# A change to a kernel

A Trainium2 kernel in raw Bass. Each change is traced through the code before it is run; then its result is given, and at the end why.

## The inputs

From the reference program:

~~~python
kernel_name = 'mk_sandwich_d1_jaxref_r4_b998a3'
~~~

The reference program's inputs, by name, type and shape:

~~~text
L0_attn_x: float32 [2, 2048, 256]
L0_attn_in_proj_W: float32 [2048, 256]
L0_attn_in_proj_b: float32 [2048]
L0_attn_conv_w: float32 [512, 4]
L0_attn_conv_b: float32 [512]
L0_attn_dyn_W: float32 [96, 512]
L0_attn_dyn_b: float32 [96]
L0_attn_dt_c: float32 [32]
L0_attn_selB_W: float32 [64, 512]
L0_attn_selC_W: float32 [64, 512]
L0_attn_seldt_W: float32 [32, 512]
L0_attn_beta_W: float32 [32, 512]
L0_attn_beta_b: float32 [32]
L0_attn_rg_W: float32 [32, 512]
L0_attn_rg_b: float32 [32]
L0_attn_ug_W: float32 [32, 512]
L0_attn_ug_b: float32 [32]
L0_attn_Q_W: float32 [1024, 512]
L0_attn_out_W: float32 [256, 512]
L0_attn_D: float32 [512]
L0_attn_rms_w: float32 [256]
L0_attn_gn_w: float32 [512]
L0_attn_gn_b: float32 [512]
L0_ffn_Wr: float32 [256, 8]
L0_ffn_W1: float32 [8, 256, 1024]
L0_ffn_b1: float32 [8, 1024]
L0_ffn_W2: float32 [8, 1024, 256]
L0_ffn_b2: float32 [8, 256]
~~~

## The kernel

This version passes the check below. Parts that the changes do not touch are left out, as marked.

~~~python
from contextlib import ExitStack
import concourse.bass as bass
from concourse import mybir
F32 = mybir.dt.float32
U32 = mybir.dt.uint32
ALU = mybir.AluOpType
ACT = mybir.ActivationFunctionType
AX = mybir.AxisListType
P = 128
B, S, DM, DI, H, HD = 2, 2048, 256, 512, 32, 16
L = S // P
KM, KI = DM // P, DI // P
NCH = S // 512
NSM = 11
E, FF = 8, 1024
FT = FF // P
NV = KI * NCH
NF = NCH * 2 * FT
KR1, KR2, WR = 3, 5, 4
US, UH = 4, 10
UNITS = [17 + 19 * i // 8 for i in range(L + 1)]
C_CW, C_CB, C_BV, C_BZ, C_D, C_GW, C_GB, C_RMS = 0, 16, 20, 24, 28, 32, 36, 40
NCOL = 42
def build(nc, x, wv, wz, wk, wq, wsm, wo, cols, bk_row, bsm_row, dtc_row, rope, ident_d, group_d,
          wr, w1, b1, w2, b2, out):
    with ExitStack() as ctx:
        def sb(name, shape, dt=F32):
            return ctx.enter_context(nc.sbuf_tensor(name, shape, dt))
        def sem(name):
            return ctx.enter_context(nc.semaphore(name))
# ... lines 31 to 50 left out
        kap_d = nc.dram_tensor("kap_d", (L, P, 2 * DI), F32).ap()
        x1_d = nc.dram_tensor("x1_d", (P, L, DM), F32).ap()
        ps = ctx.enter_context(nc.psum_tensor("ps", [P, 8, 512], F32))
        def k_ring(slot):
            return kz[:, slot * 1024:(slot + 1) * 1024].rearrange("p (i n) -> p i n", i=2)
        def k1(i):
            return k_ring(i % KR1)
        def k2_slot(j):
            return (0, 2, 1, 3, 4)[j % KR2]
        def k2(j):
            return k_ring(k2_slot(j))
        y_tok = kz[:, 5120:13312].rearrange("p (j n) -> p j n", j=L)
# ... lines 63 to 68 left out
        VB = 19 * P
        vbuf = [v.rearrange("p (j c) -> p j c", c=P) for v in
                (work[:, 0:VB], work[:, VB:2 * VB], work[:, 2 * VB:3 * VB], kz[:, 0:VB])]
        NORD = (3, 0, 1, 2)
# ... lines 73 to 82 left out
        wq_s = wshare[:, 0:4096].rearrange("p (k i n) -> p k i n", k=KI, i=2)
        cf = coef[:].rearrange("p (q j h) -> p q j h", q=11, j=L)
        G_, H_, RHO, CV, CVS = 0, 4, 8, 9, 10
        PSt = work[:, 0:3072].rearrange("p (a c n) -> p a c n", a=2, c=3)
        tmp = work[:, 3072:7680]
        NB, NS = 16, P // 16
        mt = work[:, 0:3072].rearrange("p (o i m) -> p o i m", o=2, i=3)
        mts = work[:, 0:3072].rearrange("p (o i q s) -> p o i q s", o=2, i=3, s=NS)
        starts = tmp[:, 3072:4096].rearrange("p (o m) -> p o m", o=2)
        firsts = tmp[:, 4096:4288].rearrange("p (m q) -> p m q", m=3)
        st6 = small[:, 0:96].rearrange("p (j s) -> p j s", s=6)
        mv = small[:, 96:128].rearrange("p (j s) -> p j s", s=2)
# ... lines 95 to 112 left out
        xr_loaded = sem("xr_loaded")
        wa_loaded = sem("wa_loaded")
        wq_loaded = sem("wq_loaded")
        wk_loaded = sem("wk_loaded")
        eb_loaded = sem("eb_loaded")
        w_loaded = [sem(f"w_loaded{r}") for r in range(WR)]
        k_stored = [sem(f"k_stored{r}") for r in range(KR1)]
        k_loaded = [sem(f"k_loaded{r}") for r in range(KR2)]
        x1_ready = sem("x1_ready")
        gn_ready = sem("gn_ready")
        yn_ready = sem("yn_ready")
        xl_ready = sem("xl_ready")
        xl_loaded = sem("xl_loaded")
        pool_ready = sem("pool_ready")
        ln_ready = sem("ln_ready")
        rn_ready = sem("rn_ready")
        fin_ln = sem("fin_ln")
        fn_ready = sem("fn_ready")
        x1_stored = sem("x1_stored")
        x1_loaded = sem("x1_loaded")
        k_ready = sem("k_ready")
        x_ready = sem("x_ready")
        z1_ready = sem("z1_ready")
        sum_ready = sem("sum_ready")
        out_stored = sem("out_stored")
        xc_ready = sem("xc_ready")
        xt_ready = sem("xt_ready")
        xt_done = sem("xt_done")
        xt_copied = sem("xt_copied")
        v_ready = sem("v_ready")
        v_done = sem("v_done")
        conv_done = sem("conv_done")
        u_ready = sem("u_ready")
        sm_ready = sem("sm_ready")
        sm_done = sem("sm_done")
        hd_vec = sem("hd_vec")
        hd_act = sem("hd_act")
        sp_ready = sem("sp_ready")
        st_vec = sem("st_vec")
        st_act = sem("st_act")
        rope_loaded = sem("rope_loaded")
        kq_ready = sem("kq_ready")
        kq_used = sem("kq_used")
        kb_ready = sem("kb_ready")
        ut_ready = sem("ut_ready")
        ut_used = sem("ut_used")
        end_ready = sem("end_ready")
        end_turned = sem("end_turned")
        mt_ready = sem("mt_ready")
# ... lines 162 to 194 left out
        def szb(i):
            o = (2048, 2560, 0, 512)[i % 4]
            return work[:, o:o + 512]
        def y2(n):
            return work[:, 3072 + (n % 2) * 2048:3072 + (n % 2 + 1) * 2048].rearrange("p (g t) -> p g t", g=KI)
        def k_bank(b, i):
            return 2 if b == 0 and i % 2 else 0
        def u_bank(b, i):
            return (2 if b > 0 and i < L else 4) + i % 2
        def hbuf(i):
            return hid[:, (i % 4) * 512:(i % 4 + 1) * 512]
        def k_stored_count(b, i):
            return 16 * (b * len(range(i % KR1, L - 3, KR1)) + i // KR1 + 1)
        def k_loaded_count(b, j):
            per = len([q for q in range(3, L) if q % KR2 == j % KR2])
            return 16 * (b * per + len([q for q in range(3, j + 1) if q % KR2 == j % KR2]))
        def HS(n):
            return work[:, n * 512:(n + 1) * 512].rearrange("p (j h) -> p j h", j=L)
        block = ctx.enter_context(nc.Block())
        @block.sync
        def _(sp):
            def load(dst, src):
                sp.dma_start(dst, src).then_inc(consts_loaded, 16)
            def load_x(b):
                if b > 0:
                    sp.wait_ge(y2_ready, b * NV)
                for q in range(4):
                    sp.dma_start(x_in[:, 4 * q:4 * q + 4], x[b].rearrange("(c j) d -> c j d", j=L)[:, 4 * q:4 * q + 4]
                                 ).then_inc(x_loaded[q], 16)
            def load_wa(b):
                if b > 0:
                    sp.wait_ge(kq_ready, b * 2 * L)
                sp.dma_start(wv_s, wv.rearrange("(k p) n -> p k n", p=P)).then_inc(wa_loaded, 16)
                sp.dma_start(wsm_s, wsm.rearrange("(k p) n -> p k n", p=P)).then_inc(wa_loaded, 16)
                sp.dma_start(wk_s, wk.rearrange("(k p) i n -> p k i n", p=P)).then_inc(wk_loaded, 16)
            def load_rope(b):
                sp.wait_ge(conv_done, b * NV + NV)
                sp.dma_start(HS(14), rope[:]).then_inc(rope_loaded, 16)
            def choose_experts(b):
                sp.wait_ge(idx_ready, b + 1)
                chosen = []
                for e in range(2):
                    ex = sp.value_load(idx[0:1, e:e + 1], min_val=0, max_val=E - 1)
                    chosen.append(ex)
                    sp.dma_start(b1_s[:, e], b1[bass.ds(ex, 1)].rearrange("e p f -> p (e f)")
                                 ).then_inc(eb_loaded, 16)
                    sp.dma_start(b2_s[:, e], b2[bass.ds(ex, 1)].to_broadcast([P, DM])).then_inc(eb_loaded, 16)
                return chosen
            def load_pairs(b, chosen, first, last):
                for p in range(first, last):
                    if p >= WR:
                        sp.wait_ge(d_done, b * NF + 2 * (p - WR) + 2)
                    f = 2 * (p % FT)
                    ex, f = chosen[f // FT], f % FT
                    sp.dma_start(w1_r[p % WR], w1[bass.ds(ex, 1)].rearrange("e (k p) n -> p (e k) n", p=P)
                                 [:, :, f * P:(f + 2) * P]).then_inc(w_loaded[p % WR], 16)
                    sp.dma_start(w2_r[p % WR], w2[bass.ds(ex, 1)].rearrange("e (f p) n -> p (e f) n", p=P)
                                 [:, f:f + 2, :]).then_inc(w_loaded[p % WR], 16)
            def pairs_for(units):
                return min(max((units - 1) // 2 + WR, WR), NF // 2)
# ... lines 255 to 265 left out
            for b in range(B):
# ... lines 267 to 291 left out
                for j in range(3, L):
                    if b > 0 and j == 5:
                        sp.wait_ge(out_ready, b)
                        sp.dma_start(out[b - 1].rearrange("(c j) d -> c j d", j=L), x1_back).then_inc(out_stored, 16)
# ... lines 296 to 302 left out
                    sp.dma_start(kz[:, slot * 1024:(slot + 1) * 1024], kap_d[j]).then_inc(k_loaded[j % KR2], 16)
                sp.wait_ge(kq_used, 2 * L * b + 2 * L)
                sp.dma_start(x_re, x[b].rearrange("(c j) d -> c j d", j=L)).then_inc(xr_loaded, 16)
            chosen = choose_experts(B - 1)
# ... lines 307 to 311 left out
        def _(pe):
            mm, tr = nc.tensor.matmul, nc.tensor.transpose
            def normed_x(b):
                for j in range(L):
                    pe.wait_ge(xc_ready, b * L + j + 1)
                    if j >= 2:
                        pe.wait_ge(xt_done, b * L + j - 1)
                        pe.wait_ge(xt_copied, b * L + j - 1)
                    elif b > 0 and j == 0:
                        pe.wait_ge(wbc_ready, b)
                    for k in range(KM):
                        t = tr(ps[:, 4 + 2 * k + j % 2, 0:P], x_c[:, j, k * P:(k + 1) * P], ident[:])
                    t.then_inc(xt_ready, 1)
            def values(b):
                pe.wait_ge(wa_loaded, b * 32 + 32)
                pe.wait_ge(xt_done, b * L + L)
                pe.wait_ge(xt_copied, b * L + L)
                for i in range(KI * NCH):
                    n, g = NORD[i // KI], i % KI
                    if i >= 4:
                        pe.wait_ge(v_done, b * NV + i - 3)
                    for k in range(KM):
                        t = mm(ps[:, i % 4, :], wv_s[:, k, g * P:(g + 1) * P], xnT[:, k, n * 512:(n + 1) * 512],
                               start=(k == 0), stop=(k == KM - 1))
                    t.then_inc(v_ready, 1)
            def head_projections(b):
                for j in range(L):
                    pe.wait_ge(u_ready, b * NV + KI * (j // 4 + 1))
                    if j >= 4:
                        pe.wait_ge(sm_done, b * L + j - 3)
                    for k in range(KI):
                        t = mm(ps[:, 4 + j % 4, 0:NSM * H], uT3[:, k, j * P:(j + 1) * P], wsm_s[:, k, :],
                               start=(k == 0), stop=(k == KI - 1))
                    t.then_inc(sm_ready, 1)
            def token_u(b, i, j):
                if i >= 2:
                    pe.wait_ge(ut_used, 2 * L * b + i - 1)
                if i == L:
                    pe.wait_ge(mt_ready, b * 2 + 2)
                for g in range(KI):
                    t = tr(ps[:, u_bank(b, i), g * P:(g + 1) * P], uT3[:, g, j * P:(j + 1) * P], ident[:])
                t.then_inc(ut_ready, 1)
            def key(b, i):
                j = L - 1 - i
                pe.wait_ge(kb_ready, b * L + i + 1)
                for c in range(2):
                    for k in range(KM):
                        t = mm(ps[:, k_bank(b, i) + c, :], xnT[:, k, j * P:(j + 1) * P], wk_s[:, k, c, :],
                               start=False, stop=(k == KM - 1), skip_group_check=True)
                t.then_inc(kq_ready, 1)
            def keys(b):
                for i in range(L):
                    if i > 0:
                        token_u(b, i, L - 1 - i)
                        key(b, i)
                    elif b > 0:
                        experts(b - 1, 0, UNITS[0])
                    if b > 0:
                        experts(b - 1, UNITS[i], UNITS[i + 1])
            def turn_ends(b):
                pe.wait_ge(kq_used, 2 * L * b + L)
                pe.wait_ge(ut_used, 2 * L * b + L)
                for o in range(2):
                    pe.wait_ge(end_ready, b * 2 + o + 1)
                    if o:
                        pe.wait_ge(mt_ready, b * 2 + 1)
                    for c in range(3):
                        for g in range(KI):
                            t = tr(ps[:, (3 * o + c) % 4, g * P:(g + 1) * P],
                                   tmp[:, 1536 * o + c * 512 + g * P:1536 * o + c * 512 + (g + 1) * P], ident[:])
                    t.then_inc(end_turned, 1)
            def turn_starts(b):
                pe.wait_ge(scan_done, b + 1)
                for o in range(2):
                    for g in range(KI):
                        t = tr(ps[:, 6 + o, g * P:(g + 1) * P], starts[:, o, g * P:(g + 1) * P], ident[:])
                t.then_inc(start_ready, 1)
            def turn_y(b, j):
                pe.wait_ge(kq_used, 2 * L * b + L + j + 1)
                if j >= 2:
                    pe.wait_ge(yt_done, b * L + j - 1)
                else:
                    pe.wait_ge(start_used, b + 1)
                for g in range(KI):
                    for i in range(2):
                        t = mm(ps[:, 6 + j % 2, g * P:(g + 1) * P], k2(j)[:, i, g * P:(g + 1) * P], ident[:],
                               start=(i == 0), stop=(i == 1))
                t.then_inc(yt_ready, 1)
            def queries(b):
                pe.wait_ge(wq_loaded, b * 16 + 16)
                pe.wait_ge(mt_ready, b * 2 + 2)
                token_u(b, L, 0)
                for j in range(L):
                    if j + 1 < L:
                        token_u(b, L + j + 1, j + 1)
                    if j >= 2:
                        pe.wait_ge(kq_used, 2 * L * b + L + j - 1)
                    for c in range(2):
                        for k in range(KI):
                            t = mm(ps[:, 2 * (j % 2) + c, :], uT3[:, k, j * P:(j + 1) * P], wq_s[:, k, c, :],
                                   start=(k == 0), stop=(k == KI - 1))
                    t.then_inc(kq_ready, 1)
                    if j == 0:
                        turn_starts(b)
                    if j >= 2:
                        turn_y(b, j - 2)
                for c in range(2):
                    gate_tile(b, 2 * c)
                    gate_tile(b, 2 * c + 1)
                    turn_y(b, L - 2 + c)
            def gate_tile(b, i):
                n, g = i // KI, i % KI
                if i < 4:
                    pe.wait_ge(kq_used, 2 * L * b + 2 * L - 1 + i // 2)
                else:
                    pe.wait_ge(sz_ready, b * NV + i - 3)
                for k in range(KM):
                    t = mm(ps[:, i % 4, :], wz_s[:, k, g * P:(g + 1) * P],
                           xnT[:, k, n * 512:(n + 1) * 512], start=(k == 0), stop=(k == KM - 1))
                t.then_inc(z_ready, 1)
            def group_sums(b):
                pe.wait_ge(yt_done, b * L + L)
                pe.wait_ge(gq_ready, b + 1)
                mm(ps[:, 6, 0:8], group[:], gq.rearrange("p g s -> p (g s)"),
                   start=True, stop=True).then_inc(gsum_ready, 1)
            def gates_and_output(b):
                pe.wait_ge(ut_used, 2 * L * b + 2 * L)
                for n in range(NCH):
                    if n + 1 < NCH:
                        for g in range(KI):
# ... lines 442 to 466 left out
            def router(b):
                pe.wait_ge(pooled_ready, b + 1)
                for k in range(KM):
                    t = mm(ps[0:1, 6, 0:E], pooled[:, k:k + 1], wr_s[:, k, :], start=(k == 0), stop=(k == KM - 1))
                t.then_inc(logit_ready, 1)
                pe.wait_ge(wrow_ready, b + 1)
                mm(ps[:, 7, 0:2], onerow[:], wrow[:, 0:2], start=True, stop=True).then_inc(wb_ready, 1)
            def experts(b, first, last):
                def up(i):
                    f = i % (2 * FT)
                    p, r, n = i // 2, i // 2 % WR, i // (2 * FT)
                    if i == 0:
                        pe.wait_ge(eb_loaded, b * 64 + 64)
                    pe.wait_ge(w_loaded[r], 32 * (b * (NF // 2 // WR) + p // WR + 1))
                    if i >= 2:
                        pe.wait_ge(h_done, b * NF + i - 1)
                    for k in range(KM):
                        t = mm(ps[:, 4 + i % 2, :], w1_r[r][:, k, (f % 2) * P:(f % 2 + 1) * P],
                               x2T[:, k, n * 512:(n + 1) * 512], start=(k == 0), stop=(k == KM - 1))
                    t.then_inc(h_ready, 1)
                def down(i):
                    f = i % (2 * FT)
                    p, r, n = i // 2, i // 2 % WR, i // (2 * FT)
                    pe.wait_ge(h_done, b * NF + i + 1)
                    pe.wait_ge(w2s_ready, b * (NF // 2) + p + 1)
                    if f == 0 and n > 0:
                        pe.wait_ge(f_used, b * NCH + n)
                    for q in range(4):
                        t = mm(ps[:, 6 + q // 2, (q % 2) * DM:(q % 2 + 1) * DM], hbuf(i)[:, q * P:(q + 1) * P],
                               w2_r[r][:, f % 2, :], start=(f == 0 and q % 2 == 0), stop=(f == 2 * FT - 1),
                               skip_group_check=True)
                    t.then_inc(d_done, 1)
# ... lines 499 to 506 left out
            for b in range(B):
# ... lines 508 to 512 left out
                if b > 0:
                    token_u(b, 0, L - 1)
                pe.wait_ge(sm_done, b * L + L)
                if b == 0:
                    token_u(b, 0, L - 1)
                keys(b)
                turn_ends(b)
# ... lines 520 to 529 left out
        def _(act):
            n_chain = [0]
            af = nc.scalar.activation
            def link(ins):
                n_chain[0] += 1
                ins.then_inc(act_chain, 1)
                act.wait_ge(act_chain, n_chain[0])
            def root(b, k, dst, src, eps):
                act.wait_ge(st_vec, b * 5 + k)
                af(dst, src, ACT.Sqrt, bias=eps).then_inc(st_act, 1)
            def normed_x(b):
                root(b, 1, t1, mv[:, :, 1], eps5)
                root(b, 2, t1, t0, eps6)
                for j in range(L):
                    act.wait_ge(xt_ready, b * L + j + 1)
                    af(xnT[:, 0, j * P:(j + 1) * P], ps[:, 4 + j % 2, 0:P], ACT.Copy,
                       scale=col[:, C_RMS:C_RMS + 1]).then_inc(xt_done, 1)
            def key_bias(b, i):
                ahead = 2 if b == 0 else 1
                if i >= ahead:
                    act.wait_ge(kq_used, 2 * L * b + i + 1 - ahead)
                else:
                    act.wait_ge(v_done, b * NV + NV)
                o = k_bank(b, i)
                af(ps[:, o:o + 2, :], bk_s[:].rearrange("p (i n) -> p i n", i=2), ACT.Copy).then_inc(kb_ready, 1)
# ... lines 555 to 569 left out
            def fixed_steps():
                link(af(sp_t, dtc_s[:], ACT.Abs))
                link(af(sp_t, sp_t, ACT.Exp, scale=-1.0))
                af(sp_t, sp_t, ACT.Ln, bias=one_c).then_inc(sp_ready, 1)
# ... lines 574 to 617 left out
            def silu(b, i):
                act.wait_ge(z_ready, b * NV + i + 1)
                if i == 2:
                    act.wait_ge(kq_used, 2 * L * b + 2 * L)
                if i >= 4:
                    act.wait_ge(y2_ready, b * NV + i - 3)
                g = i % KI
                af(szb(i), ps[:, i % 4, :], ACT.Silu, bias=col[:, C_BZ + g:C_BZ + g + 1]).then_inc(sz_ready, 1)
# ... lines 626 to 644 left out
            def router(b):
                act.wait_ge(idx_ready, b + 1)
                af(wrow[:, 2:3], wrow[:, 3:4], ACT.Exp).then_inc(st_act, 1)
            def experts(b, first, last):
                def evict(n):
                    act.wait_ge(d_done, b * NF + (n + 1) * 2 * FT)
                    for q in range(2):
                        t = af(r_tok[:, 4 * n + 2 * q:4 * n + 2 * q + 2, :],
                               ps[:, 6 + q, :].rearrange("p (j d) -> p j d", j=2), ACT.Copy)
                    t.then_inc(f_used, 1)
                for i in range(first, last):
# ... lines 656 to 666 left out
                    af(hbuf(i), ps[:, 4 + i % 2, :], ACT.Gelu, bias=b1_s[:, f // FT, f % FT:f % FT + 1]
                       ).then_inc(h_done, 1)
                    if f == 0 and n > 0:
                        evict(n - 1)
                if last == NF:
                    evict(NCH - 1)
            def last_root(b):
                act.wait_ge(fin_vec, b + 1)
                af(t1, mv[:, :, 1], ACT.Sqrt, bias=eps5).then_inc(fin_act, 1)
                act.wait_ge(fin_ln, b + 1)
                for j in range(L):
                    af(r_tok[:, j], r_tok[:, j], ACT.Identity, scale=rs2[:, j:j + 1], bias=nb[:, j:j + 1]
                       ).then_inc(fn_ready, 1)
# ... lines 680 to 682 left out
            for b in range(B):
# ... lines 684 to 686 left out
                if b > 0:
                    experts(b - 1, UH, UNITS[0])
                    for i in range(L):
                        experts(b - 1, UNITS[i], UNITS[i] + 1)
                        if i + 1 < L:
                            key_bias(b, i + 1)
                        experts(b - 1, UNITS[i] + 1, UNITS[i + 1])
                else:
                    for i in range(2, L):
                        key_bias(b, i)
                passes(b)
                gates_and_norms(b)
                router(b)
            experts(B - 1, 0, NF)
            last_root(B - 1)
        @block.gpsimd
        def _(pool):
            Z = tmp[:, 3072:4096].rearrange("p (a n) -> p a n", a=2)
            for b in range(B):
                for i in range(1, L - 1):
                    pool.wait_ge(z1_ready, b * (L - 1) + i)
                    pool.wait_ge(x_ready, b * (L - 1) + i + 1)
                    if i >= 2:
                        pool.wait_ge(sum_ready, b * (L - 2) + i - 1)
                    nc.gpsimd.tensor_tensor(PSt[:, :, 2], PSt[:, :, 2], Z, ALU.add).then_inc(sum_ready, 1)
        @block.vector
        def _(dve):
            n_chain = [0]
            v = nc.vector
            def link(ins):
                n_chain[0] += 1
                ins.then_inc(vec_chain, 1)
                dve.wait_ge(vec_chain, n_chain[0])
            tt, tsc = v.tensor_tensor, v.tensor_scalar
            def stt(o, a, s1, c, op0, op1):
                return v.scalar_tensor_tensor(out=o, in0=a, scalar=s1, in1=c, op0=op0, op1=op1)
            MUL, ADD, SUB, MAX = ALU.mult, ALU.add, ALU.subtract, ALU.max
            def after(n):
                dve.wait_ge(vec_chain, n)
            def mark(ins):
                n_chain[0] += 1
                ins.then_inc(vec_chain, 1)
                return n_chain[0]
            def stats(j, src):
                return mark(v.bn_stats(st6[:, j, :], src))
            def moments(seen):
                mean, var = mv[:, :, 0], mv[:, :, 1]
                after(seen)
                a = mark(tt(mean, st6[:, :, 1], st6[:, :, 4], ADD))
                d = mark(tt(dd, st6[:, :, 1], st6[:, :, 4], SUB))
                q = mark(tt(var, st6[:, :, 2], st6[:, :, 5], ADD))
                after(d)
                d = mark(stt(dd, dd, 0.25, dd, MUL, MUL))
                after(a)
                mark(tsc(mean, mean, 0.5, None, MUL))
                after(d)
                return stt(var, var, 1.0 / DM, dd, MUL, ADD)
            def inverse_std(b, k, seen):
                moments(seen).then_inc(st_vec, 1)
                dve.wait_ge(st_vec, b * 5 + k)
                dve.wait_ge(st_act, b * 6 + k)
                link(v.reciprocal(rs2, t1))
                stt(nb, mv[:, :, 0], -1.0, rs2, MUL, MUL).then_inc(ln_ready, 1)
            def x_stats(b):
                for j in range(L):
                    dve.wait_ge(x_loaded[j // 4], b * 16 + 16)
                    seen = stats(j, x_in[:, j, :])
                moments(seen).then_inc(st_vec, 1)
            def normed_x(b):
# ... lines 756 to 765 left out
                for j in range(L + 2):
                    if j < L:
                        tsc(x_c[:, j, :], x_in[:, j, :], mv[:, j, 0:1], t2[:, j:j + 1], SUB, MUL).then_inc(xc_ready, 1)
                    if j >= 2:
                        dve.wait_ge(xt_ready, b * L + j - 1)
# ... lines 771 to 773 left out
            def convolution(b):
                def coeff(g, k):
                    return col[:, C_CW + 4 * g + k:C_CW + 4 * g + k + 1]
                def acc(n, g):
                    return uT3[:, g, n * 512:(n + 1) * 512].rearrange("p (j c) -> p j c", c=P)
# ... lines 779 to 784 left out
                for n in range(NCH):
# ... lines 786 to 790 left out
                    for k in (2, 1, 0):
                        for g in range(KI):
                            after(done[g])
                            tap = stt(acc(n, g), vbuf[g][:, k + 4 * n:k + 4 * n + 4, :], coeff(g, k), acc(n, g), MUL, ADD)
                            if k > 0:
                                done[g] = mark(tap)
                            else:
                                tap.then_inc(conv_done, 1)
                        if n >= 2:
# ... lines 800 to 802 left out
            def head_tile(b, j):
                if b > 0 and j == 0:
                    dve.wait_ge(x1_stored, 16 * b)
                dve.wait_ge(sm_ready, b * L + j + 1)
                tt(sall_j[:, j], ps[:, 4 + j % 4, 0:NSM * H].rearrange("p (q h) -> p q h", q=NSM),
                   bsm_s[:].rearrange("p (q h) -> p q h", q=NSM), ADD).then_inc(sm_done, 1)
            def heads(b):
# ... lines 810 to 887 left out
                E_ = work[:, 3072:4608].rearrange("p (j q h) -> p j q h", j=L, q=3)
                rest = HS(3)
                two = work[:, 1024:1152].rearrange("p (k e h) -> p k e h", k=2, e=2)
                def pair(j):
                    e = E_[:, j, 0:2, :]
                    return bass.AP(e.tensor, e.offset, [list(e.ap[0]), [H, 2], [H, 2], [1, H]])
                def turnby(j):
                    return work[:, 0:1024].rearrange("p (k j h) -> p k j h", k=2, j=L)[:, :, j].unsqueeze(2).to_broadcast([P, 2, 2, H])
# ... lines 896 to 939 left out
                after(e)
            def by_head(ap, n):
                return ap.rearrange("p i (h d) -> p i h d", h=H) if n else ap.rearrange("p (h d) -> p h d", h=H)
            def wide(ap):
                return ap.unsqueeze(len(ap.shape)).to_broadcast([*ap.shape, HD])
            def pass_1(b):
                X = tmp[:, 0:2048].rearrange("p (a i n) -> p a i n", a=2, i=2)
                g = tmp[:, 2048:3072].rearrange("p (a n) -> p a n", a=2)
                Z = tmp[:, 3072:4096].rearrange("p (a n) -> p a n", a=2)
                vs = [tmp[:, 4096:4608], wshare[:, 2048:2560]]
                R = wshare[:, 0:2048].rearrange("p (a i n) -> p a i n", a=2, i=2)
                at = {}
                def rotate(i, a):
                    if i >= 1:
                        dve.wait_ge(k_ready, b * L + i)
                    K = by_head(ps[:, k_bank(b, i):k_bank(b, i) + 2, :], 1)
                    if a == 0:
                        dve.wait_ge(kq_ready, 2 * L * b + i + 1)
                        at["r0"] = mark(tt(by_head(R[:, 0], 1), K, wide(cf[:, G_:G_ + 2, L - 1 - i]), MUL))
                    else:
                        tt(by_head(R[:, 1], 1), K, wide(cf[:, G_ + 2:G_ + 4, L - 1 - i]), MUL).then_inc(kq_used, 1)
                def rotated(i):
                    after(at["r0"])
                    dve.wait_ge(kq_used, 2 * L * b + i + 1)
                    if i >= KR1:
                        dve.wait_ge(k_stored[i % KR1], k_stored_count(b, i - KR1))
                    tt(k1(i), R[:, :, 0], R[:, :, 1], ADD).then_inc(k_ready, 1)
                def value(i):
                    dve.wait_ge(ut_ready, 2 * L * b + i + 1)
                    if i == 2:
                        after(at["z"])
                    if i >= 3:
                        dve.wait_ge(z1_ready, b * (L - 1) + i - 2)
                    tt(by_head(vs[i % 2], 0), by_head(ps[:, u_bank(b, i), :], 0), wide(cf[:, CVS, L - 1 - i]), MUL).then_inc(ut_used, 1)
                rotate(0, 0)
                rotate(0, 1)
                value(0)
                rotated(0)
                rotate(1, 0)
# ... lines 979 to 982 left out
                rotate(1, 1)
                value(1)
                after(at["x"])
                mark(tsc(PSt[:, 0, 0], X[:, 0, 0], -1.0, 1.0, MUL, ADD))
                mark(tsc(PSt[:, 1, 1], X[:, 1, 1], -1.0, 1.0, MUL, ADD))
                mark(tsc(PSt[:, 0, 1], X[:, 0, 1], -1.0, None, MUL))
                at["p"] = mark(tsc(PSt[:, 1, 0], X[:, 1, 0], -1.0, None, MUL))
                dve.wait_ge(ut_used, 2 * L * b + 1)
                at["z"] = mark(tt(PSt[:, :, 2], k, vs[0].unsqueeze(1).to_broadcast([P, 2, DI]), MUL))
                rotated(1)
                for i in range(1, L):
# ... lines 994 to 999 left out
                    if more:
                        value(i + 1)
                        rotate(i + 1, 0)
                        rotate(i + 1, 1)
# ... lines 1004 to 1008 left out
                    at["x"] = mark(tt(X, g.unsqueeze(2).to_broadcast([P, 2, 2, DI]), kb, MUL))
                    dve.wait_ge(ut_used, 2 * L * b + i + 1)
                    if i >= 2:
                        dve.wait_ge(sum_ready, b * (L - 2) + i - 1)
                    tt(Z, g, vs[i % 2].unsqueeze(1).to_broadcast([P, 2, DI]), MUL).then_inc(z1_ready, 1)
                    after(at["x"])
                    at["p"] = mark(tt(PSt[:, :, 0:2], PSt[:, :, 0:2], X, SUB))
                dve.wait_ge(z1_ready, b * (L - 1) + L - 1)
                dve.wait_ge(sum_ready, (b + 1) * (L - 2))
                link(tt(PSt[:, :, 2], PSt[:, :, 2], Z, ADD))
            def chunk_scan(b):
                ef = endf[:].rearrange("p (o a c h) -> p o a c h", o=2, a=2, c=3)
                for o in range(2):
                    X = tmp[:, o * 1536:o * 1536 + 3072].rearrange("p (a c n) -> p a c n", a=2, c=3)
                    for a in range(2):
                        link(tt(by_head(X[:, a], 1), by_head(PSt[:, a], 1), wide(ef[:, o, a]), MUL))
                    tt(X[:, 0], X[:, 0], X[:, 1], ADD).then_inc(end_ready, 1)
                    dve.wait_ge(end_ready, b * 2 + o + 1)
                M = mts
                blocks = KI * NB
                prod = [tmp[:, 384 * m:384 * (m + 1)].rearrange("p (o i q) -> p o i q", o=2, i=3) for m in range(2)]
                part = tmp[:, 768:896].rearrange("p (o q) -> p o q", o=2)
                link(v.memset(firsts[:, 2], 1.0))
                f4 = firsts.rearrange("p m (g k) -> p g k m", g=KI)
                m4 = M[:, :, :, :, NS - 1].rearrange("p o i (g k) -> p o g k i", g=KI)
                mark(v.memset(f4[:, :, 0, 0:2], 0.0))
                dve.wait_ge(mt_ready, b * 2 + 2)
                done = n_chain[0]
                for s in range(1, NS):
                    after(done)
# ... lines 1039 to 1044 left out
                    mark(tt(M[:, :, 0:2, :, s], prod[0][:, :, 0:2], prod[1][:, :, 0:2], ADD))
                    after(p + 1)
                    done = mark(tt(M[:, :, 2, :, s], part, prod[1][:, :, 2], ADD))
                small_p = small[:, 520:544].rearrange("p (o g i) -> p o g i", o=2, g=KI)
                for k in range(NB - 1):
                    after(n_chain[0])
                    link(tt(small_p, m4[:, :, :, k], f4[:, :, k].unsqueeze(1).to_broadcast([P, 2, KI, 3]), MUL))
                    mark(v.tensor_reduce(f4[:, :, k + 1, 0:2].rearrange("p g o -> p o g"), small_p, AX.X, ADD))
                after(n_chain[0])
                s4 = starts.rearrange("p o (q s) -> p o q s", s=NS)
                apart = [tmp[:, 896 * m:896 * (m + 1)].rearrange("p (o q s) -> p o q s", o=2, s=NS - 1) for m in range(2)]
                for m in range(2):
                    t = mark(tt(apart[m], M[:, :, m, :, 0:NS - 1],
                                firsts[:, m].unsqueeze(1).unsqueeze(3).to_broadcast([P, 2, blocks, NS - 1]), MUL))
                after(t - 1)
                mark(tt(apart[0], apart[0], M[:, :, 2, :, 0:NS - 1], ADD))
                mark(v.tensor_copy(s4[:, :, :, 0], firsts[:, 0:2]))
                after(t + 1)
                tt(s4[:, :, :, 1:NS], apart[0], apart[1], ADD).then_inc(scan_done, 1)
                dve.wait_ge(scan_done, b + 1)
            def pass_2(b):
                st = work[:, 0:1024].rearrange("p (i n) -> p i n", i=2)
                sr = work[:, 1024:2048].rearrange("p (i n) -> p i n", i=2)
                Y = tmp[:, 0:1024].rearrange("p (i n) -> p i n", i=2)
                e, vh = tmp[:, 1024:1536], tmp[:, 1536:2048]
                X = tmp[:, 2048:4096].rearrange("p (a i n) -> p a i n", a=2, i=2)
                at = {}
                def value(j):
                    dve.wait_ge(ut_ready, 2 * L * b + L + j + 1)
                    if j >= 1:
                        after(at["e"])
                    tt(by_head(vh, 0), by_head(ps[:, 4 + j % 2, :], 0), wide(cf[:, CV, j]), MUL).then_inc(ut_used, 1)
                def turn(j, i):
                    after(at["st"])
                    at["o"] = mark(tt(by_head(X[:, i], 1), by_head(st, 1), wide(cf[:, H_ + 2 * i:H_ + 2 * i + 2, j]), MUL))
                def turned(j):
                    after(at["o"])
                    at["o"] = mark(tt(X[:, :, 0], X[:, :, 0], X[:, :, 1], ADD))
                def query(j):
                    after(at["o"])
                    dve.wait_ge(kq_ready, 2 * L * b + L + j + 1)
                    tt(k2(j), X[:, :, 0], ps[:, 2 * (j % 2):2 * (j % 2) + 2, :], MUL).then_inc(kq_used, 1)
                dve.wait_ge(start_ready, b + 1)
                v.tensor_copy(st, ps[:, 6:8, :]).then_inc(start_used, 1)
                value(0)
                dve.wait_ge(start_used, b + 1)
                at["st"] = n_chain[0]
                for j in range(L):
                    k = k2(j)
                    after(at["st"])
                    if j >= 3:
                        dve.wait_ge(k_loaded[j % KR2], k_loaded_count(b, j))
                    mark(tt(by_head(sr[:, 0], 0), by_head(st[:, 0], 0), wide(cf[:, RHO, j]), MUL))
                    at["sr"] = mark(tt(by_head(sr[:, 1], 0), by_head(st[:, 1], 0), wide(cf[:, RHO, j]), MUL))
                    if j >= 1:
                        turn(j - 1, 0)
                    after(at["sr"])
                    at["y"] = mark(tt(Y, k, sr, MUL))
                    if j >= 1:
                        turn(j - 1, 1)
                    after(at["y"])
                    at["e"] = mark(tt(e, Y[:, 0], Y[:, 1], ADD))
                    if j >= 1:
                        turned(j - 1)
                    after(at["e"])
                    dve.wait_ge(ut_used, 2 * L * b + L + j + 1)
                    at["e"] = mark(tt(e, vh, e, SUB))
                    if j >= 1:
                        query(j - 1)
                    after(at["e"])
                    at["y"] = mark(tt(Y, k, e.unsqueeze(1).to_broadcast([P, 2, DI]), MUL))
                    after(at["y"])
                    at["st"] = mark(tt(st, sr, Y, ADD))
                    if j + 1 < L:
                        value(j + 1)
                    if j % 4 == 2 and j > 4:
                        group_stats(b, j // 4 - 1)
                turn(L - 1, 0)
                turn(L - 1, 1)
                turned(L - 1)
                query(L - 1)
                dve.wait_ge(kq_used, 2 * L * b + 2 * L)
                group_stats(b, NCH - 1)
            def group_stats(b, n):
                dve.wait_ge(yt_done, b * L + 4 * n + 4)
                for g in range(KI):
                    link(v.bn_stats(gst6[:, g, n, :], y_tok[:, 4 * n:4 * n + 4, g * P:(g + 1) * P]))
            def group_norm(b):
                for g in range(KI):
                    link(v.bn_aggr(gmv[:, g, :], gst6[:, g].rearrange("p n s -> p (n s)")))
                link(v.tensor_copy(gq[:, :, 0], gmv[:, :, 0]))
                link(tt(gq[:, :, 1], gmv[:, :, 0], gmv[:, :, 0], MUL))
                tt(gq[:, :, 1], gq[:, :, 1], gmv[:, :, 1], ADD).then_inc(gq_ready, 1)
                dve.wait_ge(gq_ready, b + 1)
                dve.wait_ge(gsum_ready, b + 1)
                link(v.tensor_copy(gsb, ps[:, 6, 0:8].rearrange("p (g s) -> p g s", s=2)))
                link(tt(gt, gsb[:, :, 0], gsb[:, :, 0], MUL))
                tt(gt, gsb[:, :, 1], gt, SUB).then_inc(st_vec, 1)
                dve.wait_ge(st_vec, b * 5 + 3)
                dve.wait_ge(st_act, b * 6 + 3)
                link(v.reciprocal(gA, gt))
                link(tt(gA, gA, col[:, C_GW:C_GW + KI], MUL))
                link(tt(gB, gsb[:, :, 0], gA, MUL))
                tt(gB, col[:, C_GB:C_GB + KI], gB, SUB).then_inc(gn_ready, 1)
            def residual(b, n):
                for j in range(4 * n, 4 * n + 4):
                    dve.wait_ge(xl_ready, b * L + j + 1)
                    dve.wait_ge(o_ready, b * L + j + 1)
                    tt(r_tok[:, j], r_tok[:, j], ps[:, 4 + j % 4, 0:DM], ADD).then_inc(o_used, 1)
                    if j > 0:
                        dve.wait_ge(o_used, b * L + j)
                        seen = stats(j - 1, r_tok[:, j - 1])
                if n == NCH - 1:
                    dve.wait_ge(o_used, b * L + L)
                    seen = stats(L - 1, r_tok[:, L - 1])
                return seen
            def gates_and_norms(b):
                dve.wait_ge(xr_loaded, b * 16 + 16)
                def gated(i):
                    return work[:, 1024 + (i % 2) * 512:1536 + (i % 2) * 512]
                def gate(i):
                    n, g = i // KI, i % KI
                    dve.wait_ge(yn_ready, b * NV + i + 1)
                    if i >= 2:
                        dve.wait_ge(y2_ready, b * NV + i - 1)
                    return mark(tt(gated(i).rearrange("p (j c) -> p j c", c=P),
                                   y_tok[:, 4 * n:4 * n + 4, g * P:(g + 1) * P],
                                   szb(i).rearrange("p (j c) -> p j c", c=P), MUL))
                def skip(i):
                    n, g = i // KI, i % KI
                    stt(y2(n)[:, g, :], uT3[:, g, n * 512:(n + 1) * 512], col[:, C_D + g:C_D + g + 1], gated(i), MUL, ADD).then_inc(y2_ready, 1)
# ... lines 1176 to 1200 left out
            def choose(b):
                dve.wait_ge(pool_ready, b + 1)
                tsc(pooled, ps[:, 4:6, 0], 1.0 / S, None, MUL).then_inc(pooled_ready, 1)
                dve.wait_ge(logit_ready, b + 1)
                link(v.tensor_copy(lg, ps[0:1, 6, 0:E]))
                link(v.max(mx8, lg))
                link(v.max_index(idx[:], mx8, lg))
                tt(wrow[:, 3:4], mx8[:, 1:2], mx8[:, 0:1], SUB).then_inc(idx_ready, 1)
            def expert_weights(b):
                dve.wait_ge(idx_ready, b + 1)
                dve.wait_ge(st_act, b * 6 + 6)
                link(tsc(wrow[:, 1:2], wrow[:, 2:3], 1.0, None, ADD))
                link(v.reciprocal(wrow[:, 0:1], wrow[:, 1:2]))
                tt(wrow[:, 1:2], wrow[:, 0:1], wrow[:, 2:3], MUL).then_inc(wrow_ready, 1)
                dve.wait_ge(wrow_ready, b + 1)
                dve.wait_ge(wb_ready, b + 1)
                v.tensor_copy(wbc, ps[:, 7, 0:2]).then_inc(wbc_ready, 1)
                dve.wait_ge(wbc_ready, b + 1)
            def expert_norm(b):
                x1 = x1_tok if b == B - 1 else x1_back
                b2c = b2_s[:, 0]
                dve.wait_ge(eb_loaded, b * 64 + 64)
                link(tsc(b2c, b2c, wbc[:, 0:1], None, MUL))
                link(stt(b2c, b2_s[:, 1], wbc[:, 1:2], b2c, MUL, ADD))
                for j in range(L):
                    dve.wait_ge(f_used, b * NCH + j // 4 + 1)
                    t = mark(tt(r_tok[:, j], r_tok[:, j], b2c, ADD))
                    if j > 0:
                        after(t - (2 if j > 1 else 1))
                        stats(j - 1, r_tok[:, j - 1])
                after(t)
# ... lines 1232 to 1265 left out
def program(nc, arrays):
    def dram(name, a):
        return nc.dram_tensor(f"in_{name}", a.shape, F32, kind="ExternalInput").ap()
    args = {name: dram(name, a) for name, a in arrays.items()}
    out = nc.dram_tensor("out", (B, S, DM), F32, kind="ExternalOutput").ap()
    build(nc, **args, out=out)
# ... lines 1272 to 1277 left out
    def by_component(w):
        return np.moveaxis(w.reshape(-1, 2, w.shape[-1]), 1, 0)
    def tiles(v):
        return v.reshape(-1, P).T
# ... lines 1282 to 1307 left out
~~~

## The check

Each version is built for the chip and then run in the instruction-level simulator with its race detector on. The run must end, and the outputs must be finite and agree with the reference within bounds. A version can fail by a data race, a semaphore race, a deadlock, NaN or inf, wrong values, a read of memory that it has not written, or a refusal by the build. The simulator fills memory that was never written with NaN and refuses most reads of bytes that still belong to an earlier tile.

## Change 1, to the kernel above

~~~diff
--- before.py
+++ after.py
@@ -134,6 +134,8 @@
         x_ready = sem("x_ready")
         z1_ready = sem("z1_ready")
         sum_ready = sem("sum_ready")
+        turn_ready = sem("turn_ready")
+        turned_ready = sem("turned_ready")
         out_stored = sem("out_stored")
         xc_ready = sem("xc_ready")
         xt_ready = sem("xt_ready")
@@ -401,10 +403,12 @@
                 pe.wait_ge(wq_loaded, b * 16 + 16)
                 pe.wait_ge(mt_ready, b * 2 + 2)
                 token_u(b, L, 0)
-                for j in range(L):
-                    if j + 1 < L:
-                        token_u(b, L + j + 1, j + 1)
+                token_u(b, L + 1, 1)
+                for j in range(L):
+                    if 1 <= j < L - 2:
+                        token_u(b, L + j + 2, j + 2)
                     if j >= 2:
+                        turn_y(b, j - 2)
                         pe.wait_ge(kq_used, 2 * L * b + L + j - 1)
                     for c in range(2):
                         for k in range(KI):
@@ -413,8 +417,7 @@
                     t.then_inc(kq_ready, 1)
                     if j == 0:
                         turn_starts(b)
-                    if j >= 2:
-                        turn_y(b, j - 2)
+                        token_u(b, L + 2, 2)
                 for c in range(2):
                     gate_tile(b, 2 * c)
                     gate_tile(b, 2 * c + 1)
@@ -709,6 +712,10 @@
                     if i >= 2:
                         pool.wait_ge(sum_ready, b * (L - 2) + i - 1)
                     nc.gpsimd.tensor_tensor(PSt[:, :, 2], PSt[:, :, 2], Z, ALU.add).then_inc(sum_ready, 1)
+                X = tmp[:, 2048:4096].rearrange("p (a i n) -> p a i n", a=2, i=2)
+                for j in range(L - 1):
+                    pool.wait_ge(turn_ready, b * (L - 1) + j + 1)
+                    nc.gpsimd.tensor_tensor(k2(j), X[:, :, 0], X[:, :, 1], ALU.add).then_inc(turned_ready, 1)
         @block.vector
         def _(dve):
             n_chain = [0]
@@ -1066,29 +1073,29 @@
                 st = work[:, 0:1024].rearrange("p (i n) -> p i n", i=2)
                 sr = work[:, 1024:2048].rearrange("p (i n) -> p i n", i=2)
                 Y = tmp[:, 0:1024].rearrange("p (i n) -> p i n", i=2)
-                e, vh = tmp[:, 1024:1536], tmp[:, 1536:2048]
+                e = tmp[:, 1024:1536]
+                vh = [tmp[:, 1536:2048], tmp[:, 4096:4608]]
                 X = tmp[:, 2048:4096].rearrange("p (a i n) -> p a i n", a=2, i=2)
                 at = {}
                 def value(j):
                     dve.wait_ge(ut_ready, 2 * L * b + L + j + 1)
-                    if j >= 1:
-                        after(at["e"])
-                    tt(by_head(vh, 0), by_head(ps[:, 4 + j % 2, :], 0), wide(cf[:, CV, j]), MUL).then_inc(ut_used, 1)
+                    if j >= 2:
+                        after(at["s"][j % 2])
+                    tt(by_head(vh[j % 2], 0), by_head(ps[:, 4 + j % 2, :], 0), wide(cf[:, CV, j]), MUL).then_inc(ut_used, 1)
                 def turn(j, i):
                     after(at["st"])
-                    at["o"] = mark(tt(by_head(X[:, i], 1), by_head(st, 1), wide(cf[:, H_ + 2 * i:H_ + 2 * i + 2, j]), MUL))
-                def turned(j):
-                    after(at["o"])
-                    at["o"] = mark(tt(X[:, :, 0], X[:, :, 0], X[:, :, 1], ADD))
+                    if i == 0 and j >= 1:
+                        dve.wait_ge(turned_ready, b * L + j)
+                    at["t"] = mark(tt(by_head(X[:, i], 1), by_head(st, 1), wide(cf[:, H_ + 2 * i:H_ + 2 * i + 2, j]), MUL))
                 def query(j):
-                    after(at["o"])
+                    dve.wait_ge(turned_ready, b * L + j + 1)
                     dve.wait_ge(kq_ready, 2 * L * b + L + j + 1)
-                    tt(k2(j), X[:, :, 0], ps[:, 2 * (j % 2):2 * (j % 2) + 2, :], MUL).then_inc(kq_used, 1)
+                    tt(k2(j), k2(j), ps[:, 2 * (j % 2):2 * (j % 2) + 2, :], MUL).then_inc(kq_used, 1)
                 dve.wait_ge(start_ready, b + 1)
                 v.tensor_copy(st, ps[:, 6:8, :]).then_inc(start_used, 1)
                 value(0)
                 dve.wait_ge(start_used, b + 1)
-                at["st"] = n_chain[0]
+                at["st"], at["s"] = n_chain[0], {}
                 for j in range(L):
                     k = k2(j)
                     after(at["st"])
@@ -1102,26 +1109,32 @@
                     at["y"] = mark(tt(Y, k, sr, MUL))
                     if j >= 1:
                         turn(j - 1, 1)
-                    after(at["y"])
-                    at["e"] = mark(tt(e, Y[:, 0], Y[:, 1], ADD))
+                        after(at["y"])
+                        tt(e, Y[:, 0], Y[:, 1], ADD).then_inc(turn_ready, 1)
+                    else:
+                        after(at["y"])
+                        at["e"] = mark(tt(e, Y[:, 0], Y[:, 1], ADD))
+                    if j + 1 < L:
+                        value(j + 1)
+                    if j >= 2:
+                        query(j - 2)
                     if j >= 1:
-                        turned(j - 1)
-                    after(at["e"])
+                        dve.wait_ge(turn_ready, b * (L - 1) + j)
+                    else:
+                        after(at["e"])
                     dve.wait_ge(ut_used, 2 * L * b + L + j + 1)
-                    at["e"] = mark(tt(e, vh, e, SUB))
-                    if j >= 1:
-                        query(j - 1)
+                    at["e"] = at["s"][j % 2] = mark(tt(e, vh[j % 2], e, SUB))
                     after(at["e"])
                     at["y"] = mark(tt(Y, k, e.unsqueeze(1).to_broadcast([P, 2, DI]), MUL))
                     after(at["y"])
                     at["st"] = mark(tt(st, sr, Y, ADD))
-                    if j + 1 < L:
-                        value(j + 1)
-                    if j % 4 == 2 and j > 4:
+                    if j % 4 == 3 and j > 4:
                         group_stats(b, j // 4 - 1)
                 turn(L - 1, 0)
                 turn(L - 1, 1)
-                turned(L - 1)
+                query(L - 2)
+                after(at["t"])
+                tt(k2(L - 1), X[:, :, 0], X[:, :, 1], ADD).then_inc(turned_ready, 1)
                 query(L - 1)
                 dve.wait_ge(kq_used, 2 * L * b + 2 * L)
                 group_stats(b, NCH - 1)
~~~

### Trace

1. The hunks, in order.
 - Two semaphores are added, `turn_ready` and `turned_ready`.
 - PE `queries`: `token_u` runs one tile further ahead, and `turn_y(b, j - 2)` moves before the query matmuls (banks 4/5, 6/7, 0 to 3).
 - GpSimd gains L-1 adds per batch, X to `k2(j)`.
 - DVE `pass_2`: `vh` becomes two buffers, tmp 1536:2048 and 4096:4608. `turned` goes away, and `query` multiplies `k2(j)` in place.
 - The DVE loop: `e` carries `turn_ready`, `value(j+1)` moves earlier, `query` lags by two, `group_stats` moves to j%4==3, and the tail is rewritten.

2. Are the PE tokens complete? Tokens 0 and 1 come before the loop and token 2 inside j=0. `if 1 <= j < L - 2` gives j=1..13, so tokens 3..15. That is 16 tokens, once each and in order, so the `ut_ready` counts L+1..2L match `value(j)`. Banks are `4 + i % 2` on PE and `4 + j % 2` on DVE; L=16 is even, so they agree.

3. Bank 4/5 reuse. Token m waits for `ut_used` at L+m-1, which means values 0..m-2 are consumed. Token 2 (bank 4) needs value(0), token 3 (bank 5) value(1), and token 15 value(13). Token 1 still precedes the first query matmuls, as before, with `ut_used` L already met from `turn_ends`. Each same-bank read is finished before the overwrite.

4. Deadlock at the start? DVE waits for `start_ready`, then copies and runs value(0). PE issues tokens 0 and 1, q0 and `turn_starts` without needing a pass 2 value; token 2 then waits for value(0), which follows `start_ready`. DVE trip 0 needs token 1 for value(1), already issued. Trip 1 needs token 2, and trip 2 needs token 3, issued at PE j=1 once value(1) of trip 0 is done.

5. Deadlock in the middle, PE j=8? Token 10 needs value(8), issued in DVE trip 7. `turn_y(6)` needs `kq_used` L+7, so query(6), in DVE trip 8 after value(9). Value(9) needs token 9, issued at PE j=7, and query(6) needs q6, earlier still. No loop. The q8 matmuls wait for the same `kq_used` L+7 before overwriting banks 0 and 1. At the end, j=15: `turn_y(13)` needs query(13), in trip 15. Query(14) and query(15) follow the loop; q15 needs only query(13). Gate tiles 0 and 1 wait for 2L-1, that is query(14), the last reader of banks 0/1; tiles 2 and 3 wait for 2L.

6. `turn_ready` counts. DVE increments it on trips 1..15, so L-1=15 per batch. The pool add j waits for b*15+j+1, reached on trip j+1. Batch 1 begins at 15. DVE trip j waits for b*15+j before it reads `e`. All increments come from DVE.

7. Does that increment cover the two X writes? `turn(j-1, 1)` is marked, but only `after(at["y"])` precedes the add to `e`, and `at["y"]` is an earlier mark. The increment sits on the later instruction. The Trainium skill's PSUM page states that the VectorE queue is strict FIFO, and engine-attached updates fire on completion. The kernel already leans on this: `tensor_copy(s4[:, :, :, 0], ...)` is marked t+2, only t+1 is waited for, and PE sees just `scan_done`. This X handoff has the same form, so the pool sees both halves.

8. X write after the pool's read. `turn(j,0)` waits for `turned_ready` b*L+j, so pool add j-1 has finished. Example: turn(1,0) in trip 2 waits for 1, add 0, released by `turn_ready` 1 from trip 1. turn(15,0) waits for 15, add 14, released in trip 15. `turn(j,1)` follows on the same queue. turn(0,0) has no wait; its space tmp 2048:4096 held `starts`, whose PE reader is closed by `start_ready`.

9. `turned_ready` has two writers. The pool gives 15 and DVE one. The DVE add to `k2(L - 1)` comes after `query(L - 2)`, which waited for b*16+15, so every pool increment has arrived. query(15) waits for 16. Batch 1's pool increments need `turn_ready` 16, later on DVE than that wait. No wait can be met by the wrong increments.

10. `k2(j)` overwritten while still a key? Both reads of `k` in trip j end before `at["st"]`, waited for before turn(j,0), hence before `turn_ready` j+1. For L-1 the same wait sits in `turn(L - 1, 0)`. Slots 0, 2, 1 for j=0, 1, 2 hold k1(15), k1(14), k1(13). Their last stores were i=12, 11, 10, waited for in `rotated`. From j=3, DVE waits for `k_loaded` first. query(j) waits for `turned_ready` b*L+j+1, and `turn_y(j)` for query(j).

11. Reload of a slot. The wait before the `kap_d[j]` load is left out. The reload of slot 0 for j=5 must already follow `turn_y(0)`; that occurs at PE j=2 and needs query(0) of trip 2, well before trip 5. The longer lag leaves two trips between, so no cycle arises from the printed side.

12. The second `vh`, work 7168:7680. It equals HS(14), the rope, and vs[0] of pass 1, and `firsts` of the scan. Rope is reloaded only after the next batch's `conv_done`. The last `firsts` reader precedes `scan_done`, waited for by DVE. y2 ends at 7168. Left-out lines could name this range, but no printed one does in pass 2.

13. vh timing. `value(j)` for j>=2 waits for `at["s"][j % 2]`, the subtraction of j-2: value(2) in trip 1 takes the key 0 set in trip 0. The subtraction waits for `ut_used` L+j+1, so its value has landed.

14. st, sr, Y and e. st is rewritten after a mark later than both turns. `e` is rewritten after `at["st"]`, which follows its reader `Y = k*e`. Read of the new `e`: trip 0 `after(at["e"])`, others `turn_ready`. Closed.

15. Group statistics: j=7, 11, 15 give n=0, 1, 2, with `yt_done` 4, 8, 12. The last needs `turn_y(11)`, at PE j=13 after query(11) in trip 13. The final call takes n=3.

16. Legality. The pool add takes [128,2,512] fp32 operands, all SBUF; GpSimd touches no PSUM. Each core works on its own partitions, so consecutive adds need no cross-core wait. `query` reads one PSUM operand and writes in place elementwise. `silu` reuses st at i=2 only after `kq_used` 2L, and turn(15) precedes that increment.

17. Weighing: every count, buffer and bank examined closes. The riskiest new access is the pool's read of X[:, 1] written by `turn(j-1, 1)`, closed by the in-order `tt(e, ...).then_inc(turn_ready, 1)`. The residue is the left-out reload wait and hidden aliases of work 7168:7680. The forecast is a pass.

Verdict before the run: it passes the check (chance of passing: 84 in 100).

### Result

The version passed the check. It also gave the right result on a Trainium2 chip.

## Why change 1 passed

A near version deadlocked:

~~~text
DeadlockException: Deadlock detected!
simulate(): machine quiescent with 66 timeline(s) still parked — deadlock:
  core 0 I-1024: parked on SemWait { wait: SyncWait { sync_type: semaphore, id: 160, ant_name: Some("ut_used"), wait_mode: sem_ge_imm, wait_value: Some(17), wait_reg: None }, receive_overhead_ns: 29 }
  core 0 I-105: parked on SemWait { wait: SyncWait { sync_type: semaphore, id: 167, ant_name: Some("yt_ready"), wait_mode: sem_ge_imm, wait_value: Some(1), wait_reg: None }, receive_overhead_ns: 0 }
[cut]
~~~

From that version to this one:

~~~diff
--- before.py
+++ after.py
@@ -406,5 +406,5 @@
                 token_u(b, L + 1, 1)
                 for j in range(L):
-                    if j + 2 < L:
+                    if 1 <= j < L - 2:
                         token_u(b, L + j + 2, j + 2)
                     if j >= 2:
@@ -418,4 +418,5 @@
                     if j == 0:
                         turn_starts(b)
+                        token_u(b, L + 2, 2)
                 for c in range(2):
                     gate_tile(b, 2 * c)
~~~

The place that could most easily break is the first query step on PE. `token_u(b, L + 2, 2)` must pass `pe.wait_ge(ut_used, 2 * L * b + i - 1)`, which is 17 for batch 0. Pass 1 brings `ut_used` to 16, and the 17th increment is `value(0)` of `pass_2`. DVE issues `value(0)` only after `dve.wait_ge(start_ready, b + 1)`, and `start_ready` comes from `turn_starts(b)`, which PE issues in trip 0.

The near version has `if j + 2 < L:` at the top of the trip, so it issues token 2 before `turn_starts(b)`. PE then waits for 17 while DVE waits for `start_ready`. The message fits this: I-1024 is parked on `ut_used` at 17, by the value likely the PE wait in `token_u`; the printed part does not show the DVE wait. I-105, parked on `yt_ready` at 1, is likely the consumer of `turn_y`, which PE never reaches.

This version's `if 1 <= j < L - 2:` skips trip 0 at the top, and `token_u(b, L + 2, 2)` stands after `turn_starts(b)`. Later tokens need only values that DVE can reach: token 3 needs `value(1)` of DVE trip 0, and token 10 needs `value(8)` of DVE trip 7.

The rule comes from the code: one engine's waits block everything it issues later, so the producer of `start_ready` must precede a wait that depends on it.

The trace in hindsight. The forecast was right. Step 4 decided it: "token 2 then waits for value(0), which follows `start_ready`", with `turn_starts` issued before it. That is the order the near version broke. Recounted, step 3's wait values, step 5's trips, step 6's 15 increments, step 9's totals, step 10's slots and step 15's group trips all agree with the code. 

Steps 11 and 12 rested partly on left-out lines: the wait before the `kap_d[j]` load, and other uses of work 7168:7680. The pass shows that neither fails in the check, and the chip run gave the right result. Step 7's handoff of `X[:, 1]` through the later `turn_ready` increment was accepted by the race detector.

To carry over. When an instruction with a semaphore wait is moved earlier on an engine to run further ahead, list what its producer itself waits for, and check that every increment in that chain that this same engine makes is issued before the moved wait, the first trip above all.
